# A change to a kernel

A Trainium2 kernel in raw Bass. Each change is traced through the code before it is run; then its result is given, and at the end why.

## The inputs

The reference program's inputs, by name, type and shape:

~~~text
x: float32 [4, 256, 128]
ctx_768: float32 [4, 512, 96]
L0_xattn_Wq: float32 [128, 512]
L0_xattn_Wk: float32 [96, 512]
L0_xattn_Wv: float32 [96, 512]
L0_xattn_Wo: float32 [512, 128]
L0_xattn_bo: float32 [128]
L0_ffn_w1: float32 [128, 512]
L0_ffn_b1: float32 [512]
L0_ffn_w2: float32 [512, 128]
L0_ffn_b2: float32 [128]
L1_xattn_Wq: float32 [128, 128]
L1_xattn_bq: float32 [128]
L1_xattn_Wk: float32 [96, 128]
L1_xattn_bk: float32 [128]
L1_xattn_Wv: float32 [96, 128]
L1_xattn_bv: float32 [128]
L1_xattn_W1: float32 [128, 256]
L1_xattn_b1: float32 [256]
L1_xattn_W2: float32 [256, 128]
L1_xattn_b2: float32 [128]
L1_ffn_Wg: float32 [128, 8]
L1_ffn_W1: float32 [8, 128, 512]
L1_ffn_W2: float32 [8, 512, 128]
L1_ffn_W3: float32 [8, 128, 512]
~~~

## The kernel

This version passes the check below. Parts that the changes do not touch are left out, as marked.

~~~python
from contextlib import ExitStack
import concourse.bass as bass
from concourse import mybir
ALU = mybir.AluOpType
ACT = mybir.ActivationFunctionType
F32 = mybir.dt.float32
F16 = mybir.dt.float16
I32 = mybir.dt.int32
AX_X = mybir.AxisListType.X
P = 128
B = 4
S = 256
T = 2
C = 512
CD = 96
KT = C // P
# ... lines 17 to 19 left out
FF = 4
# ... lines 21 to 26 left out
SEL0 = 64
SEL1 = 96
VW = DH1 + 1
# ... lines 30 to 36 stand in the diff
        "ident": 3.46, "down0": 0.76, "q1_ln": 5.19, "q1_xn": 5.34, "q1_xT": 1.66, "q1": 9.34, "k1": 2.61,
        "bounce": 9.52, "sT": 0.08, "oT": (4.08, 0.82), "aT": (3.6, 0.93), "y0": (3.23, 1.35), "v0": (4.7, 1.22),
        "k0": (-3.25, 0.76), "q0_ln": -6.62, "q0_xn": -1.88, "q0_xT": -0.3, "q0": (0.99, 0.95), "v1": 0.3,
        "zeros": -0.77, "wipe": -3.06, "init": (1.9, 2.63), "stack": 2.57, "rows": 3.42},
    1: {"max": (1.92, 0.8), "av": (1.04, 0.72), "f_ln": 1.67, "f_xn": 10.53, "f_xT": -6.55, "up0": (1.44, 0.53),
# ... lines 42 to 49 left out
SHIFTED = {
# ... lines 51 to 116 left out
    (7, 'place'): 12.22, (7, 'q1'): 12.16, (7, 'q1_ln'): 10.64, (7, 'q1_xT'): 16.15, (7, 'q1_xn'): 1.87,
    (7, 'rank'): 10.22, (7, 'round'): 2.49, (7, 'route'): 19.43, (7, 'rows'): 0.8, (7, 'sT'): 3.64,
    (7, 'send'): 24.75, (7, 'shares'): 16.74, (7, 'slope'): 9.45, (7, 'split'): (-0.51, 1.6), (7, 'stack'): 4.54,
    (7, 'stage'): (1.81, 1.72), (7, 'up0'): (-2.99, 0.88), (7, 'v1'): 0.87, (7, 'y0'): (-2.38, 1.92),
# ... lines 121 to 130 stand in the diff
        heads = H0 if it < B else H1
        if place >= heads:
            it, place = it + 1, place - heads
        placed.append((it, place, len(placed), step))
    first = [("init", 0), ("warm", 10), ("ln", "q0", 0), ("split_w", 0), ("cT", 0), ("warm", 6), ("xn", "q0", 0), ("k0", 0, 0), ("warm", 4), ("xT", "q0", 0), ("k0", 0, 1), ("k0", 0, 2), ("k0", 0, 3),
# ... lines 136 to 146 left out
    for it in range(2 * B):
        layer, b = it // B, it % B
        heads = H0 if layer == 0 else H1
        at = PLACES[layer]
        def step(name, *what, n=0):
            place = SHIFTED.get((it, name), at[name])
# ... lines 153 to 221 left out
        if it == 2 * B - 2:
# ... lines 223 to 225 left out
            for name in ("route", "shares", "compare", "rank", "best", "count", "place", "weights", "send", "fetch"):
                step(name, name, 0)
            for q in range(GROUPS):
                step("gT", "gT", 0, q, n=q)
    order = [what for _, _, _, what in sorted(placed)]
# ... lines 231 to 239 stand in the diff
                ("xT", "q1", b), ("q1", b), ("y1", b), ("ln", "ex", b), ("xn", "ex", b), ("xT", "ex", b), ("logits", b)]
        at = [order.index(what) for what in turn]
        assert at == sorted(at), turn
    return order
# ... lines 244 to 254 left out
def build(nc, t, out):
    ctx = ExitStack()
    with ctx:
        def sb(name, shape, dt=F32):
            return ctx.enter_context(nc.sbuf_tensor(name, shape, dt))
        def sem(name):
            return ctx.enter_context(nc.semaphore(name))
        def sems(name, n):
            return [sem(f"{name}{i}") for i in range(n)]
        ident = sb("ident", [P, P])
        x_sb = sb("x_sb", [P, B * T, P])
        cT = sb("cT", [CD, 2, B * C], F16)
# ... lines 267 to 295 left out
        v0 = sb("v0", [P, 2, KT, H0 * DH0])
        VR = VW * H1 + 32 - VW
        v1 = v0[:, 0, :, :].rearrange("p k n -> p (k n)")[:, 0:2 * KT * VR].rearrange("p (b k n) -> p b k n", b=2, k=KT)
        stage = v0[:, 1, 0:2, :]
        probs = sb("probs", [P, 8, KT * S])
# ... lines 301 to 303 left out
        xT = sb("xT", [P, 2, S])
        late = kS[:, 0, :, :].rearrange("p h n -> p (h n)").bitcast(F32)
        room = kx[:, :, :, :].rearrange("p s m n -> p (s m n)").bitcast(F32)
        at = [0]
        def part(n, dt=F32):
            n = -(-n * (2 if dt is F16 else 4) // 4)
            at[0] += n
            v = room[:, at[0] - n:at[0]]
            return v if dt is F32 else v.bitcast(dt)
# ... lines 313 to 335 left out
        taken, takenT0 = late[:, 0:SLOTS * WIDE], late[:, SLOTS * WIDE:SLOTS * (WIDE + P)].bitcast(F16)
        taken = taken.rearrange("p (t n) -> p t n", n=WIDE)
        before = part(P, F16)
        all_ones = part(P, F16)
        expert_id = part(2 * SLOTS).bitcast(I32).rearrange("p (i t) -> p i t", i=2)
# ... lines 341 to 346 stand in the diff
            return xe[:, i, :] if i < NT else rows1[:, i - NT, 0:P]
        gs = sb("gs", [P, 4, NT])
        tri = sb("tri", [P, E, E])
# ... lines 350 to 353 left out
        psums = sb("psums", [P, 4, S])
        mrow = sb("mrow", [4, S], F16)
        sg = probs[:, 0, :].rearrange("p (a b) -> p a b", a=2)
        hp = probs[:, 1, :].rearrange("p (a b) -> p a b", a=2)
# ... lines 358 to 363 stand in the diff
                  for v in (takenT0, probs[:, 5:7, :].rearrange("p i n -> p (i n)")[:, 0:SLOTS * P].bitcast(F16))]
        p_sc = ctx.enter_context(nc.psum_tensor("p_sc", [P, 2, 512], F32))
        p_o = ctx.enter_context(nc.psum_tensor("p_o", [P, 2, 512], F32))
        p_misc = ctx.enter_context(nc.psum_tensor("p_misc", [P, 4, 512], F32))
        d_in = [nc.dram_tensor(f"slots_in{i}", (SLOTS * P, (P, WIDE)[i]), F32).ap() for i in range(2)]
        d_out = nc.dram_tensor("slots_out", (SLOTS * P, P), F32).ap()
        d_rows = nc.dram_tensor("token_rows", (3 + 2 * NT * P + SLOTS * P, P), F32).ap()
# ... lines 371 to 373 left out
        ld_wk0, ld_w0, ld_wc, ld_w1, ld_w2 = (sem(f"ld_{n}") for n in ("wk0", "w0", "wc", "w1", "w2"))
        wc_hi, wc_split, c_hi = sem("wc_hi"), sem("wc_split"), sem("c_hi")
        ld_stage = sems("ld_stage", 2)
        stage_free = sem("stage_free")
        stack_copied = sem("stack_copied")
        warm_set = sem("warm_set")
        const_pe, zero_kb, stack_init = sem("const_pe"), sem("zero_kb"), sem("stack_init")
        misc_full = sems("misc_full", 4)
        misc_free = sems("misc_free", 4)
        ln_var, ln_rstd, ln_xn = sem("ln_var"), sem("ln_rstd"), sem("ln_xn")
        k_hi, q_hi = sem("k_hi"), sem("q_hi")
        kA_landed, qA_landed = sems("kA_landed", 2), sems("qA_landed", 2)
        kB_landed, qB_landed = sem("kB_landed"), sem("qB_landed")
        kS_landed, qS_landed = sems("kS_landed", 2), sems("qS_landed", 2)
        k_bounced, q_bounced = sem("k_bounced"), sem("q_bounced")
        rows_set = sem("rows_set")
        sc_full, sc_free = sems("sc_full", 2), sems("sc_free", 2)
        sums_set = sem("sums_set")
        av_done, o_free = sem("av_done"), sem("o_free")
        f0b1_set, breaks, nodes, hidden = sem("f0b1_set"), sem("breaks"), sem("nodes"), sem("hidden")
        gate_dif, gate_exp, ex_kept = sem("gate_dif"), sem("gate_exp"), sem("ex_kept")
        mask_set, slots_set, experts_set = sem("mask_set"), sem("slots_set"), sem("experts_set")
        zeroed, sent, taken_hi = sem("zeroed"), sem("sent"), sem("taken_hi")
        ld_taken = sems("ld_taken", GROUPS)
        gu_full, sg_done, hp_done, hT_full, hh_done, hl_done = (sem(n) for n in ("gu_full", "sg_done", "hp_done", "hT_full", "hh_done", "hl_done"))
# ... lines 399 to 404 stand in the diff
        dve_chain, pool_chain = sem("dve_chain"), sem("pool_chain")
        stored = sem("stored")
# ... lines 407 to 415 stand in the diff
                pe.wait_ge(misc_free[bank], use - 1)
            misc[key] = (bank, use)
            return p_misc[:, bank, :], misc_full[bank]
        def misc_wait(eng, key):
            bank, use = misc[key]
            eng.wait_ge(misc_full[bank], use)
            return p_misc[:, bank, :], misc_free[bank]
        def misc_done(eng, key):
            bank, use = misc[key]
            eng.wait_ge(misc_free[bank], use)
# ... lines 426 to 433 left out
        def _(pe):
            def transposes(key, parts):
                ps, full = misc_take(pe, key)
                at = 0
# ... lines 438 to 441 left out
                last.then_inc(full, 1)
            def context(b):
# ... lines 444 to 448 left out
            def warm(n):
# ... lines 450 to 452 left out
            def keys0(b, m):
# ... lines 454 to 457 left out
                ps, full = misc_take(pe, ("k0", b, m))
                for i, (ws, cs) in enumerate(((0, 0), (1, 0), (0, 1))):
                    last = pe.matmul(ps, wc[:, ws, m * P:(m + 1) * P], cT[:, cs, b * C:(b + 1) * C], start=(i == 0), stop=(i == 2))
                last.then_inc(full, 1)
            def values0(b, kt):
                if b == 0 and kt == 0:
                    pe.wait_ge(wc_split, 2)
                ps, full = misc_take(pe, ("v0", b, kt))
# ... lines 466 to 468 left out
                last.then_inc(full, 1)
            def xt(kind, b):
# ... lines 471 to 473 left out
            def queries0(b, i):
# ... lines 475 to 478 left out
                ps, full = misc_take(pe, ("q0", b, i))
# ... lines 480 to 482 left out
                last.then_inc(full, 1)
            def maxima(layer, b, h):
# ... lines 485 to 495 left out
                for i in range(T):
                    ps, full = misc_take(pe, ("max", layer, b, h, i))
                    pe.matmul(ps, q[:, i * P:(i + 1) * P], k, start=True, stop=True).then_inc(full, 1)
            def rows(layer, b, g):
# ... lines 500 to 503 left out
            def scores(layer, b, h):
# ... lines 505 to 564 left out
            def project0(b, i):
# ... lines 566 to 568 left out
                ps, full = misc_take(pe, ("y0", b, i))
# ... lines 570 to 572 left out
            def up0(b, i):
                n = norms.index(("f", b))
                misc_done(pe, ("xT", "f", b))
                ps, full = misc_take(pe, ("h0", b, i))
# ... lines 577 to 579 left out
                last.then_inc(full, 1)
            def down0(b):
                pe.wait_ge(hidden, b + 1)
                ps, full = misc_take(pe, ("z0", b))
# ... lines 584 to 588 left out
                last.then_inc(full, 1)
            def keys1(b):
                if b == 0:
                    pe.wait_ge(ld_w2, 16 * 9)
                ps, full = misc_take(pe, ("k1", b))
                at = 2 * H0 * DH0
                for i, (ws, cs) in enumerate(((0, 0), (1, 0), (0, 1))):
                    last = pe.matmul(ps, wc[:, ws, at:at + P], cT[:, cs, b * C:(b + 1) * C], start=(i == 0), stop=(i == 2))
                last.then_inc(full, 1)
            def values1(b):
                ps, full = misc_take(pe, ("v1", b))
                at = 2 * H0 * DH0 + P
# ... lines 601 to 604 left out
                last.then_inc(full, 1)
            def queries1(b):
                n = norms.index(("q1", b))
                misc_done(pe, ("xT", "q1", b))
                ps, full = misc_take(pe, ("q1", b))
                pe.matmul(ps[:, 0:S], wq1[:, :], xT[:, n % 2, :], start=True, stop=True).then_inc(full, 1)
# ... lines 611 to 618 left out
            def up1(b):
                misc_done(pe, ("aT1", b))
                ps, full = misc_take(pe, ("h1", b))
                for f in range(2):
                    last = pe.matmul(ps[:, f * S:(f + 1) * S], f1w1[:, f * P:(f + 1) * P], aT[:, 0:S], start=True, stop=True)
                last.then_inc(full, 1)
            def down1(b):
                misc_done(pe, ("h1", b))
                ps, full = misc_take(pe, ("y1", b))
# ... lines 628 to 631 left out
                last.then_inc(full, 1)
            def logits(b):
                n = norms.index(("ex", b))
                misc_done(pe, ("xT", "ex", b))
                ps, full = misc_take(pe, ("logits", b))
                for i in range(T):
                    last = pe.matmul(ps[:, i * E:(i + 1) * E], xT[:, n % 2, i * P:(i + 1) * P], wg[:, :], start=True, stop=True)
                last.then_inc(full, 1)
            def count(half):
# ... lines 641 to 643 left out
                ps, full = misc_take(pe, ("count", half))
# ... lines 645 to 649 left out
                for i in range(NT):
                    last = pe.matmul(ps[:, NT * E:NT * E + E], all_ones[:, :], mask[:, i, :], start=(i == 0), stop=(i == NT - 1))
                last.then_inc(full, 1)
            def taken_t(half, q):
                pe.wait_ge(ld_taken[q], 16 * (half + 1))
                transposes(("gT", half, q), [taken[:, t, 0:P] for t in range(4 * q, min(4 * q + 4, SLOTS))])
# ... lines 656 to 662 stand in the diff
                    pe.wait_ge(experts_set, half + 1)
                misc_done(pe, ("gT", half, j // 4))
                chosen[k] = pe.value_load(expert_id[0:1, half, j:j + 1], min_val=0, max_val=E - 1)
                if k == 0:
                    pe.wait_ge(stage_free, 3 * E)
                    ring["short"] = True
                    for i in range(2):
                        pe.wait_ge(misc_free[i], ring[i])
# ... lines 671 to 673 left out
                at = slice(j * P, (j + 1) * P)
# ... lines 675 to 679 left out
            def hidden_t(k):
# ... lines 681 to 684 left out
                    pe.wait_ge(hl_done, k - 1)
                for f in range(FF):
                    last = pe.transpose(p_o[:, k % 2, f * P:(f + 1) * P], hp[:, k % 2, f * P:(f + 1) * P], ident[:, :])
# ... lines 688 to 693 stand in the diff
                    pe.matmul(ps[:, 0:2 * P], hh[:, k % 2, 0, f * P:(f + 1) * P], w, start=(f == 0), stop=False)
                for f in range(FF):
                    w = ew2[:, bass.ds(chosen[k], 1), f, 0, :].rearrange("p e n -> p (e n)")
# ... lines 697 to 703 stand in the diff
            for kind, *at in order:
                if kind in steps:
                    steps[kind](*at)
        @block.vector
        def _(dve):
            chain = [0]
            def link(ins):
                chain[0] += 1
                ins.then_inc(dve_chain, 1)
                dve.wait_ge(dve_chain, chain[0])
# ... lines 714 to 736 left out
            def split_w(n):
                cols = slice(0, H0 * DH0) if n == 0 else slice(H0 * DH0, None)
                dve.wait_ge(wc_hi, n + 1)
                dve.tensor_tensor(wc[:, 1, cols], wc_in[:, cols], wc[:, 0, cols], ALU.subtract).then_inc(wc_split, 1)
            def context(b):
                dve.wait_ge(c_hi, b + 1)
                ps, free = misc_wait(dve, ("cT", b))
                cols = slice(b * C, (b + 1) * C)
                dve.tensor_tensor(cT[:, 1, cols], ps[0:CD, :], cT[:, 0, cols], ALU.subtract).then_inc(free, 1)
            def keys0(b, m):
                dve.wait_ge(k_hi, b * M0 + m + 1)
                ps, free = misc_wait(dve, ("k0", b, m))
                dve.tensor_tensor(kx[:, 1, m, :], ps, kx[:, 0, m, :], ALU.subtract).then_inc(free, 1)
            def queries0(b, i):
                dve.wait_ge(q_hi, b * 2 + i + 1)
                ps, free = misc_wait(dve, ("q0", b, i))
                dve.tensor_tensor(qx[:, 1, 2 * i:2 * i + 2, :].rearrange("p m n -> p (m n)"), ps,
                                  qx[:, 0, 2 * i:2 * i + 2, :].rearrange("p m n -> p (m n)"), ALU.subtract).then_inc(free, 1)
            def maxima(layer, b, h):
# ... lines 756 to 758 left out
            def init(n):
# ... lines 760 to 763 left out
            def rows(layer, b, g):
# ... lines 765 to 773 left out
            def heads_t(b, i):
                ps, free = misc_wait(dve, ("oT", b, i))
                dve.tensor_tensor(a0[:, :].rearrange("p (h d) -> p h d", h=H0), ps.rearrange("p (h d) -> p h d", h=H0),
                                  rden[:, i, 0:H0].unsqueeze(2).broadcast_to([P, H0, DH0]), ALU.mult).then_inc(free, 1)
            def add_to_x(b, key, bias, tiles=slice(0, T)):
# ... lines 779 to 781 left out
                dve.tensor_tensor(biased, ps[:, 0:n * P].rearrange("p (a b) -> p a b", a=n),
                                  bias.unsqueeze(1).broadcast_to([P, n, P]), ALU.add).then_inc(free, 1)
# ... lines 784 to 838 left out
            def heads_t1(b, i):
# ... lines 840 to 842 left out
                dve.tensor_tensor(a0[:, i * P:(i + 1) * P].rearrange("p (h d) -> p h d", h=H1), cols[:, :, 0:DH1],
                                  rden[:, i, :].unsqueeze(2).broadcast_to([P, H1, DH1]), ALU.mult).then_inc(free, 1)
# ... lines 845 to 852 left out
            def route(half):
# ... lines 854 to 856 left out
                def wide(v):
                    return v.unsqueeze(2).broadcast_to([P, NT, E])
                link(dve.tensor_reduce(top, logit, AX_X, ALU.max))
                dve.tensor_tensor(dif, logit, wide(top), ALU.subtract).then_inc(gate_dif, 1)
            def shares(half):
# ... lines 862 to 867 left out
            def compare(half):
# ... lines 869 to 876 left out
            def rank(half):
# ... lines 878 to 883 left out
            def best(half):
# ... lines 885 to 891 left out
            def place(half):
                tiles, first, end, part = (tiles_of[:, i, :] for i in range(4))
# ... lines 894 to 897 left out
                ps, free = misc_wait(dve, ("count", half))
# ... lines 899 to 902 left out
                dve.scalar_tensor_tensor(pos, first.unsqueeze(1).broadcast_to([P, NT, E]), float(P),
                                         ps[:, 0:NT * E].rearrange("p (i e) -> p i e", i=NT), ALU.mult, ALU.add).then_inc(free, 1)
# ... lines 905 to 911 left out
                dve.tensor_scalar(slot_id[:, half, :, :], slot[:, 0:2, :], 1.0, None, ALU.subtract).then_inc(slots_set, 1)
# ... lines 913 to 917 left out
            def weights(half):
                slotted, this, other = (lg[:, i, :, :] for i in (7, 8, 1))
                link(dve.tensor_tensor(this, slotted, slot[:, 1, :].unsqueeze(2).broadcast_to([P, NT, E]), ALU.is_equal))
                link(dve.tensor_tensor(this, this, comb[:, :, :], ALU.mult))
# ... lines 922 to 927 stand in the diff
                at = slice(4 * q * P, min(4 * q + 4, SLOTS) * P)
                dve.tensor_tensor(takenT[half][:, 1, at], ps[:, 0:at.stop - at.start], takenT[half][:, 0, at], ALU.subtract).then_inc(free, 1)
            def numbers():
                dve.wait_ge(consts_set, 1)
# ... lines 932 to 937 stand in the diff
            def destinations():
                for q in range(GROUPS):
                    dve.wait_ge(ld_taken[q], 16 * 2)
                link(dve.tensor_tensor(is_first[:, :], taken[:, :, P + 1], slot_number[:, :], ALU.is_equal))
# ... lines 942 to 947 stand in the diff
                    dve.wait_ge(hT_full, k - 1)
                dve.tensor_tensor(hp[:, k % 2, :], sg[:, k % 2, :], p_sc[:, k % 2, :], ALU.mult).then_inc(hp_done, 1)
            def low(k):
                dve.wait_ge(hh_done, k + 1)
                dve.tensor_tensor(hh[:, k % 2, 1, :], p_o[:, k % 2, :], hh[:, k % 2, 0, :], ALU.subtract).then_inc(hl_done, 1)
            def result(k):
                dve.wait_ge(y_half, k + 1)
                if 4 <= k < SLOTS + 4:
                    dve.wait_ge(y_kept[k % 4], 16 * (k // 4))
                elif k >= 4:
                    dve.wait_ge(y_sent[k % 4], 16 * sent_of(k - 4))
                ps, free = misc_wait(dve, ("ym", k))
                dve.tensor_tensor(y_sb[:, k % 4, :], ps[:, 0:P], y_low[:, k % 2, :], ALU.add).then_inc(free, 1)
            def mix(half, i):
                if half == 0:
                    dve.wait_ge(picked[i], 16 * 2)
# ... lines 964 to 966 left out
                for s in range(2):
                    rows = picks[half][:, s if half == 0 else 1 - s, i, :]
                    last = dve.scalar_tensor_tensor(tokens, rows, share[:, half, s, i:i + 1], tokens, ALU.mult, ALU.add)
                    if s == 0:
                        link(last)
                last.then_inc(mixed, 1)
            dve.memset(warm_in.bitcast(F32), 0.0).then_inc(warm_set, 1)
# ... lines 974 to 980 stand in the diff
        @block.scalar
        def _(act):
# ... lines 983 to 985 left out
            def split_w(n):
# ... lines 987 to 995 left out
            def context(b):
                ps, _free = misc_wait(act, ("cT", b))
                act.copy(cT[:, 0, b * C:(b + 1) * C], ps[0:CD, :]).then_inc(c_hi, 1)
            def keys0(b, m):
                if b and m == 0:
                    stacked(act, b)
                ps, _free = misc_wait(act, ("k0", b, m))
                act.copy(kx[:, 0, m, :], ps).then_inc(k_hi, 1)
            def values0(b, kt):
                copy_out(v0[:, b % 2, kt, :], ("v0", b, kt))
            def xt(kind, b):
                n = norms.index((kind, b))
                copy_out(xT[:, n % 2, :], ("xT", kind, b), lambda ps: ps[:, 0:S])
            def queries0(b, i):
                if b and i == 0:
                    stacked(act, b)
                ps, _free = misc_wait(act, ("q0", b, i))
                act.copy(qx[:, 0, 2 * i:2 * i + 2, :].rearrange("p m n -> p (m n)"), ps).then_inc(q_hi, 1)
            def rows(layer, b, g):
# ... lines 1015 to 1018 left out
            def softmax(layer, b, h):
# ... lines 1020 to 1023 left out
                for half in range(2):
# ... lines 1025 to 1027 left out
                    act.activation(probs[:, h % 8, half * 512:(half + 1) * 512], p_sc[:, half, :], ACT.Exp,
                                   scale=(DH0 if layer == 0 else DH1) ** -0.5).then_inc(sc_free[half], 1)
            def outputs(layer, b, g, c):
# ... lines 1031 to 1049 left out
            def nodes_at(b):
                G, Y1 = (fixed[b // 2][:, i, :] for i in (2, 3))
                act.wait_ge(breaks, b + 1)
                act.activation(Y1, G, ACT.Gelu, bias=node_bias[:, 1:2], scale=1 / FIX).then_inc(nodes, 1)
                act.wait_ge(nodes, 2 * b + 1)
                act.activation(G, G, ACT.Gelu, bias=node_bias[:, 0:1], scale=1 / FIX).then_inc(nodes, 1)
            def keys1(b):
# ... lines 1057 to 1061 left out
                act.activation(kx[:, 0, 0, :], ps, ACT.Identity, bias=bk1[:, 0:1]).then_inc(k_hi, 1)
            def queries1(b):
# ... lines 1064 to 1068 left out
                act.activation(qx[:, 0, 0, :], ps[:, 0:S], ACT.Identity, bias=bq1[:, 0:1]).then_inc(q_hi, 1)
# ... lines 1070 to 1075 left out
            def shares(half):
                act.wait_ge(gate_dif, half + 1)
                act.activation(lg[:, 2, :, :], lg[:, 1, :, :], ACT.Exp).then_inc(gate_exp, 1)
            def taken_t(half, q):
                at = slice(4 * q * P, min(4 * q + 4, SLOTS) * P)
                ps, _free = misc_wait(act, ("gT", half, q))
                if half == 1 and q == 0:
                    act.wait_ge(av_done, 6 * B)
                act.copy(takenT[half][:, 0, at], ps[:, 0:at.stop - at.start]).then_inc(taken_hi, 1)
            def gated(k):
# ... lines 1086 to 1090 left out
                act.activation(sg[:, k % 2, :], p_misc[:, k % 2, :], ACT.Silu).then_inc(sg_done, 1)
            def high(k):
                act.wait_ge(hT_full, k + 1)
                if k >= 2:
                    misc_wait(act, ("ym", k - 2))
                act.copy(hh[:, k % 2, 0, :], p_o[:, k % 2, :]).then_inc(hh_done, 1)
            def result(k):
                ps, _free = misc_wait(act, ("ym", k))
# ... lines 1099 to 1105 stand in the diff
                if kind in steps:
                    steps[kind](*at)
        @block.gpsimd
        def _(pool):
            chain = [0]
            def link(ins):
                chain[0] += 1
                ins.then_inc(pool_chain, 1)
                pool.wait_ge(pool_chain, chain[0])
# ... lines 1115 to 1123 left out
            def init(n):
# ... lines 1125 to 1143 left out
            def sums(b, h):
# ... lines 1145 to 1150 left out
                tiles = [probs[:, h % 8, kt * S:(kt + 1) * S] for kt in range(KT)]
                link(pool.tensor_tensor(psums[:, h % 4, :], tiles[0], tiles[1], ALU.add))
                link(pool.tensor_tensor(psums[:, h % 4, :], psums[:, h % 4, :], tiles[2], ALU.add))
                pool.tensor_tensor(psums[:, h % 4, :], psums[:, h % 4, :], tiles[3], ALU.add).then_inc(sums_set, 1)
                pool.wait_ge(sums_set, u + 1)
# ... lines 1156 to 1162 stand in the diff
                        pool.wait_ge(sent, 16 * 2 * (half * NT + i))
# ... lines 1164 to 1179 stand in the diff
                    pool.wait_ge(dest_set, 1)
                pool.indirect_dma_start(d_rows, bass.IndirectOffsetOnAxis(ap=dest[:, k - SLOTS:k - SLOTS + 1], axis=0),
                                        y_sb[:, k % 4, :], None).then_inc(y_sent[k % 4], 16)
# ... lines 1183 to 1191 left out
            def split(c):
                w, e = (c % 2, c // 2) if c < 2 * E else (2, c - 2 * E)
                pool.wait_ge(ld_stage[c % 2], 16 * (c // 2 + 1))
                if w < 2:
                    high, low, whole = ew[w][:, e, 0, :], ew[w][:, e, 1, :], stage[:, c % 2, :]
                else:
                    high, low, whole = ew2[:, e, :, 0, :], ew2[:, e, :, 1, :], stage[:, c % 2, :].rearrange("p (f n) -> p f n", f=FF)
                link(pool.tensor_copy(high, whole))
                pool.tensor_tensor(low, whole, high, ALU.subtract).then_inc(stage_free, 1)
# ... lines 1201 to 1210 left out
            steps = {"ln": norm, "sum": sums, "init": init, "send": send, "consts": consts, "pick": pick, "dn": to_tokens, "split": split}
# ... lines 1212 to 1215 left out
        def _(sp):
# ... lines 1217 to 1222 left out
            sp.dma_start(x_sb[:, 0:T, :], x_in[:, 0, :, :]).then_inc(ld_x[0], 16)
            sp.dma_start(wq0[:, :], t["L0_xattn_Wq"]).then_inc(ld_w0, 16)
            sp.dma_start(wc_in[:, H0 * DH0:2 * H0 * DH0], t["L0_xattn_Wv"]).then_inc(ld_wc, 16)
            for i, name in enumerate(("L1_xattn_Wk", "L1_xattn_Wv")):
                at = 2 * H0 * DH0 + i * P
                sp.dma_start(wc_in[:, at:at + P], t[name]).then_inc(ld_wc, 16)
            sp.dma_start(raw[:, KT:, :], t["ctx_768"][1:B].rearrange("b (k p) d -> p (b k) d", p=P)).then_inc(ld_c[1], 16)
            sp.dma_start(x_sb[:, T:, :], t["x"][1:B].rearrange("b (i p) d -> p (b i) d", p=P)).then_inc(ld_x[1], 16)
            def stack0(b):
                def part(dst, src, i, low, landed):
                    sp.dma_start(dst[:, b % 2, i::2, :], src[64 * i:64 * i + 64, low, :, :]).then_inc(landed, 16)
# ... lines 1234 to 1248 left out
            def bounce(b):
# ... lines 1250 to 1254 left out
            def stack1(b):
# ... lines 1256 to 1259 left out
                for i in range(2):
                    heads = slice(8 * i, 8 * i + 8)
                    for scr, dst, landed in ((dk, kS, kS_landed), (dq, qS, qS_landed)):
# ... lines 1263 to 1269 stand in the diff
                misc_done(sp, ("z0", 1))
                sp.wait_ge(stack_init, 5)
                sp.dma_start(kS[3 * DH1:P, 1, :, :], kS[3 * DH1:P, 0, :, :]).then_inc(stack_copied, 16)
            experts = [t["L1_ffn_W1"], t["L1_ffn_W3"], t["L1_ffn_W2"].rearrange("e (f p) d -> e p f d", p=P)]
            def stage_in(c):
# ... lines 1275 to 1285 left out
            def fetch(half):
# ... lines 1287 to 1289 left out
                for q in range(GROUPS):
# ... lines 1291 to 1293 left out
                    sp.dma_start(taken[:, tiles, 0:(P, WIDE)[half]],
                                 d_in[half].rearrange("(t p) n -> p t n", p=P)[:, tiles, :]).then_inc(ld_taken[q], 16)
            def keep(k):
                if k >= SLOTS:
                    return
# ... lines 1299 to 1317 stand in the diff
                sp.dma_start(wo0[:, :, :], t["L0_xattn_Wo"].rearrange("(m p) n -> p m n", p=P)).then_inc(ld_w1, 16)
                sp.dma_start(f0w1[:, :], t["L0_ffn_w1"]).then_inc(ld_w1, 16)
                sp.dma_start(f0w2[:, :, :], t["L0_ffn_w2"].rearrange("(m p) n -> p m n", p=P)).then_inc(ld_w1, 16)
# ... lines 1321 to 1323 left out
                for dst, src in ((wq1, "L1_xattn_Wq"), (f1w1, "L1_xattn_W1"),
                                 (wg, "L1_ffn_Wg"), (f1b1, "L1_xattn_b1"), (bq1, "L1_xattn_bq"), (bk1, "L1_xattn_bk")):
                    sp.dma_start(dst[:, :], t[src]).then_inc(ld_w2, 16)
# ... lines 1327 to 1337 stand in the diff
def kernel(**inputs):
    import numpy as _np
    import concourse.bacc as _bacc
# ... lines 1341 to 1344 left out
    for name in _INS:
# ... lines 1346 to 1348 left out
        if name in ("L1_xattn_Wq", "L1_xattn_bq", "L1_xattn_Wk", "L1_xattn_bk"):
            axis = 0 if a.shape[1] == 1 else 1
# ... lines 1351 to 1358 left out
~~~

## The check

Each version is built for the chip and then run in the instruction-level simulator with its race detector on. The run must end, and the outputs must be finite and agree with the reference within bounds. A version can fail by a data race, a semaphore race, a deadlock, NaN or inf, wrong values, a read of memory that it has not written, or a refusal by the build. The simulator fills memory that was never written with NaN and refuses most reads of bytes that still belong to an earlier tile.

## Change 1, to the kernel above

~~~diff
--- before.py
+++ after.py
@@ -30,7 +30,9 @@
 NT = B * T // 2
 SLOTS = 2 * NT + E - 1
 GROUPS = -(-SLOTS // 4)
-WIDE = P + 2
+WIDE = P + 4
+LATE = 4
+DIRECT = 2 * SLOTS - LATE
 PLACES = {
     0: {"max": (1.86, 0.79), "sum": -0.41, "av": (3.3, 0.77), "f_ln": -2.84, "f_xn": -2.17, "f_xT": 4.05,
         "up0": (1.6, 0.1), "round": 7.85, "floor": 1.73, "nodes": -2.0, "slope": 6.04, "interp": 1.03,
@@ -121,10 +123,9 @@
     (7, 'y1'): 9.74}
 REST = [(0.12, 'oT1', 3, 0), (0.72, 'oT1', 3, 1), (1.17, 'aT1', 3), (1.4, 'h1', 3), (1.55, 'y1', 3),
         (1.93, 'ln', 'ex', 3), (2.05, 'xn', 'ex', 3), (3.06, 'xT', 'ex', 3), (3.27, 'logits', 3),
-        (3.63, 'compare', 1), (3.68, 'rank', 1), (31.7, 'route', 1), (31.71, 'shares', 1), (31.72, 'best', 1), (31.73, 'weights', 1),
+        (3.63, 'compare', 1), (3.68, 'rank', 1), (3.52, 'route', 1), (3.7, 'shares', 1), (4.55, 'best', 1), (4.86, 'weights', 1), (27.3, 'tags'),
         (4.79, 'count', 1), (4.84, 'place', 1), (5.44, 'send', 1), (8.85, 'fetch', 1), (13.62, 'gT', 1, 0),
-        (15.75, 'gT', 1, 1), (17.72, 'gT', 1, 2), (18.76, 'gT', 1, 3), (17.5, 'pick', 0), (19.7, 'pick', 1), (21.7, 'pick', 2),
-        (23.7, 'pick', 3), (20.9, 'mix', 0, 0), (22.9, 'mix', 0, 1), (24.9, 'mix', 0, 2), (26.9, 'mix', 0, 3), (2.25, 'numbers'), (16.05, 'dest')]
+        (15.75, 'gT', 1, 1), (17.72, 'gT', 1, 2), (18.76, 'gT', 1, 3), (2.25, 'numbers'), (16.05, 'dest')]
 def schedule():
     placed = []
     def put(it, place, *step):
@@ -231,9 +232,15 @@
     placed = []
     for k in range(2 * SLOTS):
         placed += [(k, ("gu", k)), (k + 1.3, ("hT", k)), (k + 2.6, ("dn", k))]
+        if k >= DIRECT:
+            placed += [(k + 1.2, ("hot", k)), (k + 2.65, ("parts", k)), (k + 3.65, ("add", k))]
     placed += [(at, tuple(what)) for at, *what in REST]
+    placed += [(SLOTS + (2.3 if n < 2 else 2 * n - 0.35), ("pick", n // 2, n % 2)) for n in range(2 * NT)]
+    placed += [(SLOTS + 4.9 + 3.8 * i, ("mix", 0, i)) for i in range(NT)]
+    placed += [(29.0, ("back",))]
+    placed += [(at, ("mix", 1, i)) for i, at in enumerate((30.4, 30.7, 31.4, 31.5))]
     order += [what for at, what in sorted(placed, key=lambda step: step[0])]
-    order += [("back",)] + [("mix", 1, i) for i in range(NT)]
+    order += [("final", i) for i in range(2)]
     for b in range(B):
         turn = [("y0", b, 1), ("ln", "f", b), ("xn", "f", b), ("xT", "f", b), ("up0", b, 0), ("up0", b, 1), ("round", b), ("floor", b),
                 ("nodes", b), ("slope", b), ("interp", b), ("ident", b), ("down0", b), ("ln", "q1", b), ("xn", "q1", b),
@@ -341,6 +348,9 @@
         slot_id = part(4 * NT).bitcast(I32).rearrange("p (h s t) -> p h s t", h=2, s=2)
         share = part(4 * NT).rearrange("p (h s t) -> p h s t", h=2, s=2)
         rows1 = part(NT * WIDE).rearrange("p (t n) -> p t n", n=WIDE)
+        two_shares, slot_share, share_gap = (part(NT * 2).rearrange("p (t s) -> p t s", s=2), part(LATE), part(LATE))
+        iota = sb("iota", [P, NT * P], F16)
+        late_slots = slice(SLOTS - LATE, SLOTS)
         slot_number, own_row, is_first = part(SLOTS), part(SLOTS), part(SLOTS)
         dest = part(SLOTS).bitcast(I32)
         def expert_rows(i):
@@ -358,6 +368,8 @@
         hh = probs[:, 2, :].bitcast(F16).rearrange("p (b s n) -> p b s n", b=2, s=2)
         y_low = probs[:, 3, 0:2 * P].rearrange("p (b n) -> p b n", b=2)
         y_sb = probs[:, 3, 2 * P:6 * P].rearrange("p (b n) -> p b n", b=4)
+        hot = psums[:, :, :].rearrange("p a n -> p (a n)").bitcast(F16).rearrange("p (i n) -> p i n", n=NT * P)
+        y_parts = probs[:, 3, 6 * P:8 * P].bitcast(F16).rearrange("p (b s n) -> p b s n", b=2, s=2)
         picks = [probs[:, 4, :].rearrange("p (s i n) -> p s i n", s=2, i=NT),
                  probs[:, 7, :].rearrange("p (i s n) -> p s i n", s=2, i=NT)]
         takenT = [v.rearrange("p (s n) -> p s n", s=2)
@@ -399,6 +411,7 @@
         y_half, y_set = sem("y_half"), sem("y_set")
         y_kept, picked = sems("y_kept", 4), sems("picked", NT)
         consts_set = sem("consts_set")
+        tags_set, hot_set, y_high, y_low_set, y_added, added = (sem(n) for n in ("tags_set", "hot_set", "y_high", "y_low_set", "y_added", "added"))
         dest_set, y_back = sem("dest_set"), sems("y_back", NT)
         y_sent = sems("y_sent", 4)
         mixed = sem("mixed")
@@ -407,9 +420,9 @@
         order = schedule()
         norms = [tuple(at) for kind, *at in order if kind == "ln"]
         misc = {}
-        ring = {"short": False, 0: 0, 1: 0, 2: 0, 3: 0}
+        ring = {"short": False, "direct": False, 0: 0, 1: 0, 2: 0, 3: 0}
         def misc_take(pe, key):
-            bank = len(misc) % 4 if not ring["short"] else 2 + len(misc) % 2
+            bank = len(misc) % 4 if not ring["short"] else 2 + len(misc) % 2 if not ring["direct"] else 2
             ring[bank] += 1
             use = ring[bank]
             if use > 1:
@@ -656,7 +669,16 @@
             def numbers():
                 pe.wait_ge(consts_set, 1)
                 ps, full = misc_take(pe, ("numbers",))
-                pe.matmul(ps[:, 0:SLOTS], before[:, :], all_ones[:, 0:SLOTS], start=True, stop=True).then_inc(full, 1)
+                pe.matmul(ps[:, 0:SLOTS], before[:, :], all_ones[:, 0:SLOTS], start=True, stop=True)
+                pe.matmul(ps[:, P:2 * P], all_ones[:, :], before[:, :], start=True, stop=True).then_inc(full, 1)
+            def add_direct(k):
+                pe.wait_ge(hot_set, k - DIRECT + 1)
+                pe.wait_ge(y_low_set, k - DIRECT + 1)
+                for i in range(NT):
+                    for s in range(2):
+                        last = pe.matmul(p_misc[:, 3, i * P:(i + 1) * P], hot[:, k - DIRECT, i * P:(i + 1) * P], y_parts[:, k % 2, s, :],
+                                         start=(k == DIRECT and i == s == 0), stop=(k == 2 * SLOTS - 1 and i == NT - 1 and s == 1))
+                last.then_inc(y_added, 1)
             def gate_up(k):
                 half, j = k // SLOTS, k % SLOTS
                 if j == 0:
@@ -688,6 +710,9 @@
                 last.then_inc(hT_full, 1)
             def down(k):
                 pe.wait_ge(hl_done, k + 1)
+                if k == DIRECT:
+                    ring["direct"] = True
+                    pe.wait_ge(misc_free[3], ring[3])
                 ps, full = misc_take(pe, ("ym", k))
                 for f in range(FF):
                     w = ew2[:, bass.ds(chosen[k], 1), f, :, :].rearrange("p e s n -> p (e s n)")
@@ -697,7 +722,7 @@
                     last = pe.matmul(ps[:, 0:P], hh[:, k % 2, 1, f * P:(f + 1) * P], w, start=False, stop=(f == FF - 1))
                 last.then_inc(full, 1)
             chosen = {}
-            steps = {"count": count, "numbers": numbers, "gT": taken_t, "hT": hidden_t, "warm": warm, "cT": context, "k0": keys0, "v0": values0, "xT": xt, "q0": queries0, "max": maxima, "rows": rows, "sc": scores,
+            steps = {"count": count, "numbers": numbers, "add": add_direct, "gT": taken_t, "hT": hidden_t, "warm": warm, "cT": context, "k0": keys0, "v0": values0, "xT": xt, "q0": queries0, "max": maxima, "rows": rows, "sc": scores,
                      "av": attend, "sT": sums_t, "oT": heads_t, "aT": heads_back, "y0": project0, "up0": up0, "down0": down0,
                      "k1": keys1, "v1": values1, "q1": queries1, "oT1": heads_t1, "aT1": heads_back1, "h1": up1, "y1": down1,
                      "logits": logits, "gu": gate_up, "dn": down}
@@ -922,6 +947,8 @@
                 link(dve.tensor_tensor(other, comb[:, :, :], this, ALU.subtract))
                 dve.tensor_reduce(share[:, half, 0, :], other, AX_X, ALU.add)
                 link(dve.tensor_reduce(share[:, half, 1, :], this, AX_X, ALU.add))
+                if half == 1:
+                    dve.tensor_copy(rows1[:, :, P + 2:P + 4].rearrange("p t s -> p s t"), share[:, half, :, :]).then_inc(tags_set, 1)
             def taken_t(half, q):
                 dve.wait_ge(taken_hi, half * GROUPS + q + 1)
                 ps, free = misc_wait(dve, ("gT", half, q))
@@ -932,6 +959,8 @@
                 ps, free = misc_wait(dve, ("numbers",))
                 link(dve.scalar_tensor_tensor(rows1[:, :, P], turn[:, 0:NT], float(P), ps[:, 0:NT], ALU.mult, ALU.add))
                 dve.tensor_scalar(rows1[:, :, P], rows1[:, :, P], 2.0, 2.0, ALU.mult, ALU.add)
+                for i in range(NT):
+                    dve.tensor_scalar(iota[:, i * P:(i + 1) * P], ps[:, P:2 * P], 2.0, 2.0 * (i * P + 1), ALU.mult, ALU.add)
                 dve.scalar_tensor_tensor(slot_number[:, :], turn[:, :], float(P), ps[:, 0:SLOTS], ALU.mult, ALU.add).then_inc(free, 1)
                 misc_done(dve, ("numbers",))
                 link(dve.tensor_scalar(own_row[:, :], slot_number[:, :], 2.0 * NT * P + 2, None, ALU.add))
@@ -942,6 +971,25 @@
                 link(dve.scalar_tensor_tensor(own_row[:, :], taken[:, :, P], 0.0, own_row[:, :], ALU.is_equal, ALU.mult))
                 link(dve.tensor_tensor(own_row[:, :], own_row[:, :], is_first[:, :], ALU.add))
                 dve.tensor_tensor(dest[:, :], taken[:, :, P], own_row[:, :], ALU.add).then_inc(dest_set, 1)
+            def tags():
+                first, second = (taken[:, late_slots, P + 2 + s] for s in range(2))
+                link(dve.tensor_tensor(share_gap[:, :], first, second, ALU.subtract))
+                link(dve.tensor_tensor(share_gap[:, :], is_first[:, late_slots], share_gap[:, :], ALU.mult))
+                link(dve.tensor_tensor(slot_share[:, :], second, share_gap[:, :], ALU.add))
+            def one_hot(k):
+                dve.tensor_scalar(hot[:, k - DIRECT, :], iota[:, :], taken[:, k - SLOTS, P:P + 1], None, ALU.is_equal).then_inc(hot_set, 1)
+            def y_low_part(k):
+                n = k - DIRECT
+                dve.wait_ge(y_high, n + 1)
+                dve.scalar_tensor_tensor(y_parts[:, k % 2, 1, :], y_sb[:, k % 4, :], slot_share[:, n:n + 1], y_parts[:, k % 2, 0, :],
+                                         ALU.mult, ALU.subtract).then_inc(y_low_set, 1)
+            def final(i):
+                if i == 0:
+                    dve.wait_ge(mixed, 2 * NT)
+                    dve.wait_ge(y_added, LATE)
+                half_of = slice(NT + 2 * i, NT + 2 * i + 2)
+                dve.tensor_tensor(x_sb[:, half_of, :], x_sb[:, half_of, :],
+                                  p_misc[:, 3, 2 * i * P:2 * (i + 1) * P].rearrange("p (t n) -> p t n", n=P), ALU.add).then_inc(added, 1)
             def product(k):
                 dve.wait_ge(sg_done, k + 1)
                 if k >= 2:
@@ -974,7 +1022,7 @@
             steps = {"split_w": split_w, "cT": context, "ln": norm, "xn": normed, "k0": keys0, "q0": queries0, "init": init, "max": maxima, "rows": rows, "sT": sums_t, "oT": heads_t,
                      "y0": project0, "round": rounded, "floor": floor, "slope": slope, "interp": interp, "ident": identity, "down0": add0,
                      "k1": keys1, "v1": values1, "q1": queries1, "oT1": heads_t1, "y1": add1, "logits": logits, "route": route, "shares": shares, "compare": compare, "rank": rank,
-                     "best": best, "place": place, "weights": weights, "numbers": numbers, "dest": destinations, "gT": taken_t, "gu": product, "hT": low, "dn": result, "mix": mix}
+                     "best": best, "place": place, "weights": weights, "numbers": numbers, "dest": destinations, "tags": tags, "hot": one_hot, "parts": y_low_part, "final": final, "gT": taken_t, "gu": product, "hT": low, "dn": result, "mix": mix}
             for kind, *at in order:
                 if kind in steps:
                     steps[kind](*at)
@@ -1099,7 +1147,15 @@
                 if k >= 2:
                     misc_done(act, ("ym", k - 2))
                 act.copy(y_low[:, k % 2, :], ps[:, P:2 * P]).then_inc(y_half, 1)
-            steps = {"split_w": split_w, "cT": context, "k0": keys0, "v0": values0, "xT": xt, "q0": queries0, "rows": rows, "sc": softmax, "av": outputs,
+            def y_high_part(k):
+                n = k - DIRECT
+                misc_done(act, ("ym", k))
+                if n == 0:
+                    act.wait_ge(hot_set, 1)
+                if n >= 2:
+                    act.wait_ge(y_added, n - 1)
+                act.activation(y_parts[:, k % 2, 0, :], y_sb[:, k % 4, :], ACT.Identity, scale=slot_share[:, n:n + 1]).then_inc(y_high, 1)
+            steps = {"parts": y_high_part, "split_w": split_w, "cT": context, "k0": keys0, "v0": values0, "xT": xt, "q0": queries0, "rows": rows, "sc": softmax, "av": outputs,
                      "aT": heads_back, "up0": up0, "nodes": nodes_at, "k1": keys1, "q1": queries1, "aT1": heads_back1, "h1": up1,
                      "shares": shares, "gT": taken_t, "gu": gated, "hT": high, "dn": result}
             for kind, *at in order:
@@ -1156,7 +1212,9 @@
             def send(half):
                 pool.wait_ge(slots_set, half + 1)
                 if half == 0:
-                    pool.wait_ge(zeroed, 32)
+                    pool.wait_ge(zeroed, 48)
+                else:
+                    pool.wait_ge(tags_set, 1)
                 rows = xe[:, 0:NT, :] if half == 0 else rows1
                 for i in range(NT):
                     if (half == 0 and i) or (half == 1 and i % 2 == 0):
@@ -1164,16 +1222,14 @@
                     for s in range(2):
                         pool.indirect_dma_start(d_in[half], bass.IndirectOffsetOnAxis(ap=slot_id[:, half, s, i:i + 1], axis=0),
                                                 rows[:, i, :], None).then_inc(sent, 16)
-            def pick(i):
-                for s in range(4):
-                    pool.wait_ge(y_kept[s], 16 * ((SLOTS + 3 - s) // 4))
-                if i:
-                    pool.wait_ge(picked[i - 1], 16 * 2)
-                for s in range(2):
-                    pool.indirect_dma_start(picks[0][:, s, i, :], None, d_out,
-                                            bass.IndirectOffsetOnAxis(ap=slot_id[:, 0, s, i:i + 1], axis=0)).then_inc(picked[i], 16)
+            def pick(i, s):
+                if i == s == 0:
+                    for n in range(4):
+                        pool.wait_ge(y_kept[n], 16 * ((SLOTS + 3 - n) // 4))
+                pool.indirect_dma_start(picks[0][:, s, i, :], None, d_out,
+                                        bass.IndirectOffsetOnAxis(ap=slot_id[:, 0, s, i:i + 1], axis=0)).then_inc(picked[i], 16)
             def to_tokens(k):
-                if k < SLOTS:
+                if not SLOTS <= k < DIRECT:
                     return
                 misc_done(pool, ("ym", k))
                 if k == SLOTS:
@@ -1263,7 +1319,7 @@
                         if dst is qS and i == 0:
                             sp.wait_ge(q_bounced, 32 * (b + 1))
                             if b == 1:
-                                sp.wait_ge(zeroed, 32)
+                                sp.wait_ge(zeroed, 48)
                         view = scr[b].rearrange("s (d h) n -> (s d) h n", h=H1)
                         sp.dma_start(dst[0:3 * DH1, b % 2, heads, :], view[:, heads, :]).then_inc(landed[i], 16)
             def zeros():
@@ -1299,19 +1355,26 @@
                 misc_done(sp, ("ym", k))
                 sp.dma_start(d_out.rearrange("(t p) n -> p t n", p=P)[:, k, :], y_sb[:, k % 4, :]).then_inc(y_kept[k % 4], 16)
             def back():
-                for k in range(2 * SLOTS - 4, 2 * SLOTS):
+                for k in range(DIRECT - 4, DIRECT):
                     sp.wait_ge(y_sent[k % 4], 16 * sent_of(k))
                 for i in range(NT):
                     sp.dma_start(picks[1][:, :, i, :], d_rows[2 + 2 * P * i:2 + 2 * P * (i + 1), :].rearrange("(p s) n -> p s n", s=2)).then_inc(y_back[i], 16)
+            def store_pair(i):
+                sp.wait_ge(added, i + 1)
+                half_of = slice(NT + 2 * i, NT + 2 * i + 2)
+                sp.dma_start(out.rearrange("b (i p) d -> p (b i) d", p=P)[:, half_of, :], x_sb[:, half_of, :]).then_inc(stored, 16)
             def store(half, i):
+                if half == 1:
+                    return
                 sp.wait_ge(mixed, half * NT + i + 1)
                 sp.dma_start(out.rearrange("b (i p) d -> p (b i) d", p=P)[:, half * NT + i, :], x_sb[:, half * NT + i, :]).then_inc(stored, 16)
             def wipe():
                 sp.wait_ge(stack_init, 4)
                 none = qS[:, 1, :, :].rearrange("p h n -> p (h n)").bitcast(F32)
-                for rows, wide in ((d_in[0], P), (d_in[1], WIDE)):
+                for rows, wide in ((d_in[0], P), (d_in[1], WIDE), (d_rows[2:2 + 2 * NT * P, :], P)):
+                    n = rows.shape[0] // P
                     sp.dma_start(rows.rearrange("(t p) n -> p t n", p=P),
-                                 none[:, 0:SLOTS * wide].rearrange("p (t n) -> p t n", n=wide)).then_inc(zeroed, 16)
+                                 none[:, 0:n * wide].rearrange("p (t n) -> p t n", n=wide)).then_inc(zeroed, 16)
             def rest_of_weights(n):
                 if n != 1:
                     return
@@ -1327,11 +1390,11 @@
                 sp.dma_start(f1w2[:, :, :], t["L1_xattn_W2"].rearrange("(m p) n -> p m n", p=P)).then_inc(ld_w2, 16)
                 sp.dma_start(bv1[:, :], row(t["L1_xattn_bv"])).then_inc(ld_w2, 16)
                 sp.dma_start(f1b2[:, :], row(t["L1_xattn_b2"])).then_inc(ld_w2, 16)
-            steps = {"stack0": stack0, "zeros": zeros, "bounce": bounce, "stack1": stack1, "stage": stage_in, "init": rest_of_weights, "wipe": wipe, "fetch": fetch, "dn": keep, "back": back, "mix": store}
+            steps = {"stack0": stack0, "zeros": zeros, "bounce": bounce, "stack1": stack1, "stage": stage_in, "init": rest_of_weights, "wipe": wipe, "fetch": fetch, "dn": keep, "back": back, "mix": store, "final": store_pair}
             for kind, *at in order:
                 if kind in steps:
                     steps[kind](*at)
-            sp.wait_ge(stored, 16 * B * T)
+            sp.wait_ge(stored, 16 * (NT + 2))
 _INS = ['x', 'ctx_768', 'L0_xattn_Wq', 'L0_xattn_Wk', 'L0_xattn_Wv', 'L0_xattn_Wo', 'L0_xattn_bo', 'L0_ffn_w1', 'L0_ffn_b1',
         'L0_ffn_w2', 'L0_ffn_b2', 'L1_xattn_Wq', 'L1_xattn_bq', 'L1_xattn_Wk', 'L1_xattn_bk', 'L1_xattn_Wv', 'L1_xattn_bv',
         'L1_xattn_W1', 'L1_xattn_b1', 'L1_xattn_W2', 'L1_xattn_b2', 'L1_ffn_Wg', 'L1_ffn_W1', 'L1_ffn_W2', 'L1_ffn_W3']
~~~

### Trace

1. The diff, hunk by hunk.
 - Constants: `WIDE` 130 to 132; `LATE = 4`; `DIRECT = 2*SLOTS - 4`.
 - `REST`: half 1's route, shares, best and weights move early; `tags` is added; the picks and mixes are removed.
 - `schedule`: adds `hot`, `parts`, `add`, split picks, re-timed mixes, `back` at 29.0, and `final`.
 - Buffers: `share_gap`, `slot_share`, an unused `two_shares`, `iota` (1 KiB per partition), `hot` over `psums`, `y_parts` over `probs[:, 3, 768:1024]`.
 - Semaphores: `tags_set`, `hot_set`, `y_high`, `y_low_set`, `y_added`, `added`.
 - Ring: a "direct" mode that leaves only bank 2.
 - PE: a second matmul in `numbers`, `add_direct` into bank 3, and a drain of bank 3 in `down`.
 - DVE: `rows1` columns P+2 and P+3, `iota`, `tags`, `one_hot`, `y_low_part`, `final`.
 - ACT: `y_high_part`.
 - Pool: `send` waits `zeroed` 48 and `tags_set`; picks are single; `to_tokens` stops at `DIRECT`.
 - SP: a third wipe, a shorter `back`, `store` for half 0 only, `store_pair`, and a final wait of 16*(NT+2).

2. Sizes. NT = 4. The defining line of `E` is left out. `GROUPS` is 4 by the `gT` entries 0 to 3, so `SLOTS` is 13 to 16. The old tail put `route` at 31.7, directly after a last `dn` at 2*SLOTS - 1 + 2.6. With SLOTS = 15 that is 31.6, so E = 8, SLOTS = 15, DIRECT = 26.

3. Wipe. Does the zero source still reach? `qS` is 16 heads by 256 F16 per half if H1 is 16 (`heads = slice(8*i, 8*i+8)`, two trips), which is 2048 fp32. The need is 15*132 = 1980, and the third wipe takes 8*128 = 1024. Three DMAs give `zeroed` 48, and both waits read 48. Pool scatters into `d_rows` only after `send(0)`, so the zeros land first. In `late`, 15*(132+128) = 3900 words; the exact size of `kS` is on a line left out.

4. Tags. `weights(1)` writes `rows1[:, :, P+2:P+4]` after the `link` on the second share and increments `tags_set`. `send(1)` waits for it, and `fetch` brings all 132 columns for half 1. `tags` computes second + is_first*(first - second), matching `mix`, which uses share 0 with row 1-0. `is_first` comes from `destinations` at 16.05, before 27.3 on DVE. The new order route, compare, rank, shares depends on which `lg` planes compare and rank write; those lines are left out.

5. `iota`. The new matmul gives column sums of `before` in columns 128 to 255; if `before` counts earlier partitions, as the slot-number formula needs, column n holds n. `iota` is then 2n + 2(128i + 1), equal to the tag 2*(128t + p) + 2, at most 1024 and exact in F16. Does the second start erase the first result? The Trainium skill's PSUM page says `first_mm` clears bits, not data, and the columns are disjoint. An empty slot has tag 0, which `iota` never holds.

6. The direct path for k = 26. `hot` is at 27.2, `tags` at 27.3, `dn` at 28.6, `parts` at 28.65, `add` at 29.65. ACT waits for the `ym` free that DVE's `result` increments after `tags`, so `slot_share` and `y_sb` are ready. It increments `y_high`; DVE then sets `y_low_set`; PE waits for that and for `hot_set`. For n = 2, ACT waits `y_added` 1 before rewriting parity 0, and `add` 26 precedes `parts` 28 in the order. `down(26)` drains bank 3 (`misc_free[3]`), then later `ym` keys use bank 2 alone. Only the very first `add` matmul starts; the other column blocks find their bits cleared and overwrite, then accumulate. The accumulation closes.

7. `y_sb` reuse. `result(26..29)` waits on sends of k = 22..25, which still happen. `back` waits for the same four, one for each residue. Rows of the direct slots stay zero, so `mix(1, i)` adds nothing for them. No wait is left without its increment.

8. Picks. With SLOTS = 15 they fall at 17.3, 17.3, 18.65, 20.65, 22.65, 24.65, 26.65, 28.65. Each `picked[i]` receives two increments of 16, and `mix(0, i)` waits for 32, the full count. The mixes of half 0 fall at 19.9, 23.7, 27.5 and 31.3, each after its picks. This closes.

9. `mixed`. Does a count still name one tile? `mix` ends with `last.then_inc(mixed, 1)` whatever its half, and `store` waits `sp.wait_ge(mixed, half * NT + i + 1)`. In the old order all four half-0 mixes preceded half 1. The new places are `SLOTS + 4.9 + 3.8 * i` for half 0 and 30.4, 30.7, 31.4, 31.5 for half 1. Sorted, DVE runs:
 - (0,0) at 19.9, count 1
 - (0,1) at 23.7, count 2
 - (0,2) at 27.5, count 3
 - (1,0) at 30.4, count 4
 - (1,1) at 30.7, count 5
 - (0,3) at 31.3, count 6
 - (1,2) at 31.4, count 7
 - (1,3) at 31.5, count 8

10. SP runs the same order. After `back` it meets `mix` (1,0) and (1,1), where `store` returns at once, then (0,3), where it waits for 0*4 + 3 + 1 = 4. That count is met by `mix(1, 0)`, two mixes before `mix(0, 3)`. The DMA then reads `x_sb[:, 3, :]` for the output. Does anything else hold SP there? Its other steps in this stretch are `dn`, and `keep` returns for k >= SLOTS. So nothing holds it.

11. Does DVE write that tile later? `mix(0, 3)` updates `tokens` twice by `scalar_tensor_tensor(tokens, ..., tokens, ...)`. The line binding `tokens` is left out, but `store` sends `x_sb[:, half * NT + i, :]` as the result of that mix, so it is that tile. Between `mix(1, 0)` and `mix(0, 3)` DVE still has `result(28)`, `y_low_part(28)` and `mix(1, 1)`, so the store can be issued well before the write. The SP DMA read and the DVE write are unordered. The first three stores wait for 1, 2, 3 and are right.

12. Would another E hide this? With SLOTS = 14 the last half-0 mix is at 30.3, before 30.4, and the order would be safe. Step 2 gives 15, and 31.3 is plainly after 30.4.

13. Remaining places. `final` waits `mixed` 8 and `y_added` 4 before reading bank 3, and `store_pair` waits `added`. Stores number 4 + 2, matching 16*(NT + 2). These close.

14. Ranking. The unordered read of `x_sb` tile 3 in `store(0, 3)` follows from the printed order; it could also store an unfinished tile, but the race detector meets it first. The reordered `lg` use in step 4 and the space for `iota` are only unseen risks. The forecast is a data race on `x_sb`.

Verdict before the run: it fails with a data race (chance of passing: 6 in 100).

### Result

The version failed with a data race.

~~~text
RaceCondition: Single-core race (core 0)
WRITE(x_sb) without proper synchronization with prior op READ(x_sb) that updates stored to 64, but this WRITE only waited on stored >= 48. The prior op is SDMA packets on HWDGE queue of SP (qSPDynamicHW) engines 0,1,2,3,4,5,6,7,8,9,10,11,12,13,14,15 (#162 on engine 0).
Prior Instruction I-8754 :  SP DMACopy wait:S[mixed]>=4 out=[dt.float32@out_dram_set+49152:[[128, 128], [1, 128]]] in=[dt.float32@x_sb_set+384:[[1024, 128], [1, 128]]] queue=qSPDynamicHW mode=Copy oob_is_err=True cce_op=AluOpType.bypass single_packet=False ant_dge_precooked=True  update:S[stored]+=16
Current Instruction I-6605 : DVE TensorScalarPtr wait:S[picked3]>=32 out=[dt.float32@x_sb_set+384:[[1024, 128], [1, 128]]] in=[dt.float32@probs_set+4480:[[8192, 128], [1, 128]], dt.float32@kx_set+1187:[[2048, 128], [1, 1]], dt.float32@x_sb_set+384:[[1024, 128], [1, 128]]] op0=AluOpType.mult reverse0=False op1=AluOpType.add reverse1=False apply_transpose=False is_tensor_scalar_addr=False is_scalar_tensor_tensor=True is_tensor_tensor_scan=False negate_second_output=False  update:S[dve_chain]++1
~~~

## Trying a fix

Steps 9 to 11 found this: I-8754 is `store(0, 3)`, whose `mixed` >= 4 is met by `mix(1, 0)`; I-6605 is `mix(0, 3)` writing tile 3, at offset 384, having waited only on `stored` >= 48. The wait must count mixes in `order`.

~~~diff
--- before.py
+++ after.py
@@ -1367,5 +1367,5 @@
                 if half == 1:
                     return
-                sp.wait_ge(mixed, half * NT + i + 1)
+                sp.wait_ge(mixed, [what for what in order if what[0] == "mix"].index(("mix", half, i)) + 1)
                 sp.dma_start(out.rearrange("b (i p) d -> p (b i) d", p=P)[:, half * NT + i, :], x_sb[:, half * NT + i, :]).then_inc(stored, 16)
             def wipe():
~~~

DVE walks the same `order`, so the position of a mix gives its own count: 1, 2 and 3 stay, and `store(0, 3)` waits for 6. The two later increments follow on DVE, ordered after the counted ones. SP waits longer before `final`, but no DVE step before `mix(0, 3)` needs a later SP step, so no deadlock appears. The remaining risk is a second fault near the end, in `y_parts`, bank 3 or `final`. Chance of passing: 83 in 100.

The patched version passed the check.

The run confirms that the pair is ordered; nothing was run on a chip. The patch cures the fault: each `store` waits for its own mix and no later one, so no needed overlap is lost. `final` waits for all 2*NT mixes, whatever their order. "having waited only on `stored` >= 48" is false as written: I-6605 also waits `picked3` >= 32; the 48 is the count that the message credits it with, and no printed DVE line waits on `stored`.

## Why change 1 failed

A wait for less than the total of a shared count identifies work only by the order of the increments; this comes from the code, where every mix increments `mixed`. Before the change the half-0 mixes stood at 20.9 to 26.9 and half 1 was appended last, so `half * NT + i + 1` named its own mix. A chip would be harmed too: nothing else orders that DMA with the DVE write, so tile 3 may be stored before its half-0 sum.

The trace in hindsight. The forecast before the run was right. Steps 9 to 11 decided it and hold: 15 + 4.9 + 11.4 = 31.3, later than 30.4 and 30.7.

Step 1 is false where it calls the new `back` shorter: it waits for four sends before and after the change, only for earlier slots. Step 2 inferred SLOTS = 15 from the old place of `route`, the line defining `E` being left out. The race at the wait for 4 agrees with that; with SLOTS = 14 the mix would be at 30.3 and safe. Step 3 rested on an assumed H1, and step 11 on the unprinted binding of `tokens`, which the message confirms.

The patched version keeps the `lg` reordering and the space for `iota`, so its pass clears the first doubt for the simulator only and the second for the build.

To carry over. When steps that increment one shared counter are re-timed, sort their new places with real numbers and check that no cumulative wait can be met before the increment of the work it guards.
